# A change to a kernel

A Trainium2 kernel in Tile for eight cores. Each change is traced through the code before it is run; then its result is given, and at the end why.

## The inputs

From the reference program:

~~~python
kernel_name = 'mk_decoder_preln_d1_seqx_r4_38d478'
~~~

The reference program's inputs, by name, type and shape, before any split over the cores:

~~~text
x: bfloat16 [4, 512, 512]
ctx_1024: bfloat16 [4, 512, 256]
L0_attn_W_DKV_w: bfloat16 [128, 512]
L0_attn_W_DKV_b: bfloat16 [128]
L0_attn_W_UK_w: bfloat16 [2048, 128]
L0_attn_W_UK_b: bfloat16 [2048]
L0_attn_W_UV_w: bfloat16 [2048, 128]
L0_attn_W_UV_b: bfloat16 [2048]
L0_attn_W_KR_w: bfloat16 [64, 128]
L0_attn_W_KR_b: bfloat16 [64]
L0_attn_W_DQ_w: bfloat16 [384, 512]
L0_attn_W_DQ_b: bfloat16 [384]
L0_attn_W_UQ_w: bfloat16 [2048, 384]
L0_attn_W_UQ_b: bfloat16 [2048]
L0_attn_W_QR_w: bfloat16 [64, 128]
L0_attn_W_QR_b: bfloat16 [64]
L0_attn_W_O_w: bfloat16 [512, 2048]
L0_attn_W_O_b: bfloat16 [512]
L0_xattn_Wq: bfloat16 [128, 256]
L0_xattn_bq: bfloat16 [128]
L0_xattn_Wk: bfloat16 [128, 256]
L0_xattn_bk: bfloat16 [128]
L0_ffn_router_w: bfloat16 [8, 512]
L0_ffn_wg: bfloat16 [8, 512, 352]
L0_ffn_wu: bfloat16 [8, 512, 352]
L0_ffn_wd: bfloat16 [8, 352, 512]
L0_ffn_sg: bfloat16 [512, 704]
L0_ffn_su: bfloat16 [512, 704]
L0_ffn_sd: bfloat16 [704, 512]
~~~

## The kernel

This version passes the check below.

~~~python
import concourse.bass as bass
import concourse.tile as tile
from concourse import mybir
F32 = mybir.dt.float32
BF = mybir.dt.bfloat16
F16 = mybir.dt.float16
F32R = mybir.dt.float32r
ALU = mybir.AluOpType
ACT = mybir.ActivationFunctionType
AX = mybir.AxisListType
ALL8 = ("core_a", "core_b", "hbm")
BATCH = ("core_a", "core_b")
NH = 16
E, H = 8, 352
HS = 704
def input_shard_spec():
    return {
        "x": (BATCH, None, None),
        "ctx_1024": (BATCH, None, None),
        "L0_attn_W_UV_w": (ALL8, None),
        "L0_attn_W_UV_b": (ALL8,),
        "L0_attn_W_O_w": (None, ALL8),
    }
def kernel(tc, ins, outs):
    nc = tc.nc
    out = outs[0]
    I = {k.replace("L0_attn_", "").replace("L0_xattn_", "x").replace("L0_ffn_", "f"): v for k, v in ins.items()}
    from contextlib import ExitStack
    with ExitStack() as es:
        es.enter_context(nc.allow_non_contiguous_dma(reason="small bias columns"))
        sb = es.enter_context(tc.sbuf_pool(name="sb", bufs=1))
        wk = es.enter_context(tc.sbuf_pool(name="wk", bufs=2))
        ps = es.enter_context(tc.psum_pool(name="ps", bufs=2))
        off_pe = nc.tensor.snap((nc.tensor.partition_id() % 2) * 256)
        half_pl = nc.gpsimd.snap(nc.gpsimd.partition_id() % 2)
        wuq = sb.tile([128, NH, 384], BF, name="wuq", tag="wq")
        wuk = sb.tile([128, NH, 128], BF, name="wuk", tag="wuk")
        wuv = sb.tile([128, 2, 128], BF, name="wuv")
        wo = sb.tile([128, 4, 256], BF, name="wo")
        bq = sb.tile([128, NH], BF, name="bq")
        bv = sb.tile([128, 2], BF, name="bv")
        xraw = sb.tile([128, 4, 512], BF, name="xraw", tag="r4a")
        ctx = sb.tile([128, 4, 256], BF, name="ctx", tag="ctx")
        wdkv = sb.tile([128, 512], BF, name="wdkv")
        wdq = sb.tile([128, 3, 512], BF, name="wdq", tag="wdq")
        xbb = sb.tile([128, 2], BF, name="xbb")
        bo = sb.tile([128, 512], BF, name="bo")
        xwq = sb.tile([128, 256], BF, name="xwq")
        xwk = sb.tile([128, 256], BF, name="xwk")
        rw = sb.tile([8, 512], BF, name="rw")
        def pcol(v):
            return v[:].rearrange("(c p) -> p c", p=128)
        UQ = I["W_UQ_w"][:, :].rearrange("(h p) c -> p h c", p=128)
        UK = I["W_UK_w"][:, :].rearrange("(h p) c -> p h c", p=128)
        X = I["x"][0, :, :].rearrange("(t p) d -> p t d", p=128)
        bcol = sb.tile([128, 8], F32, name="bcol")
        nc.sync.dma_start(out=xraw[:, 0:2], in_=X[:, 0:2])
        nc.sync.dma_start(out=xraw[:, 2:4], in_=X[:, 2:4])
        nc.gpsimd.dma_start(out=bcol[:, 0:1], in_=pcol(I["W_DKV_b"]))
        nc.gpsimd.dma_start(out=bcol[:, 1:4], in_=pcol(I["W_DQ_b"]))
        nc.sync.dma_start(out=wdkv[:], in_=I["W_DKV_w"][:, :])
        nc.sync.dma_start(out=wdq[:], in_=I["W_DQ_w"][:, :].rearrange("(c p) d -> p c d", p=128))
        nc.sync.dma_start(out=wuk[:], in_=UK)
        nc.scalar.dma_start(out=bq[:], in_=pcol(I["W_UQ_b"]))
        nc.sync.dma_start(out=wuq[:, 0:4], in_=UQ[:, 0:4])
        nc.sync.dma_start(out=wo[:], in_=I["W_O_w"][:, :].rearrange("(c p) d -> p c d", p=128))
        nc.sync.dma_start(out=wuv[:], in_=I["W_UV_w"][:, :].rearrange("(h p) c -> p h c", p=128))
        nc.sync.dma_start(out=bv[:], in_=pcol(I["W_UV_b"]))
        nc.sync.dma_start(out=wuq[:, 4:8], in_=UQ[:, 4:8])
        nc.sync.dma_start(out=wuq[:, 8:12], in_=UQ[:, 8:12])
        nc.sync.dma_start(out=wuq[:, 12:16], in_=UQ[:, 12:16])
        nc.sync.dma_start(out=bo[:], in_=I["W_O_b"][:].partition_broadcast(128))
        nc.sync.dma_start(out=ctx[:], in_=I["ctx_1024"][0, :, :].rearrange("(t p) d -> p t d", p=128))
        nc.sync.dma_start(out=xwq[:], in_=I["xWq"][:, :])
        nc.sync.dma_start(out=xwk[:], in_=I["xWk"][:, :])
        nc.sync.dma_start(out=xbb[:, 0:1], in_=pcol(I["xbq"]))
        nc.sync.dma_start(out=xbb[:, 1:2], in_=pcol(I["xbk"]))
        nc.sync.dma_start(out=rw[:], in_=I["frouter_w"][:, :])
        sg = sb.tile([128, 4, HS], BF, name="sg")
        su = sb.tile([128, 4, HS], BF, name="su")
        sd = sb.tile([128, 6, 512], BF, name="sd")
        nc.sync.dma_start(out=sg[:], in_=I["fsg"][:, :].rearrange("(c p) h -> p c h", p=128))
        nc.sync.dma_start(out=su[:], in_=I["fsu"][:, :].rearrange("(c p) h -> p c h", p=128))
        nc.sync.dma_start(out=sd[:, 0:5, :], in_=I["fsd"][0:640, :].rearrange("(c p) d -> p c d", p=128))
        nc.sync.dma_start(out=sd[0:64, 5, :], in_=I["fsd"][640:704, :])
        EW = 2 * 4 * H + 3 * 512
        we = {}
        def load_expert(e, tag):
            w = sb.tile([128, EW], BF, name=f"we{e}", tag=tag)
            nc.sync.dma_start(out=w[:, 0:4 * H].rearrange("p (c h) -> p c h", c=4), in_=I["fwg"][e].rearrange("(c p) h -> p c h", p=128))
            nc.sync.dma_start(out=w[:, 4 * H:8 * H].rearrange("p (c h) -> p c h", c=4), in_=I["fwu"][e].rearrange("(c p) h -> p c h", p=128))
            nc.sync.dma_start(out=w[:, 8 * H:8 * H + 1024].rearrange("p (c d) -> p c d", c=2), in_=I["fwd"][e, 0:256, :].rearrange("(c p) d -> p c d", p=128))
            nc.sync.dma_start(out=w[0:96, 8 * H + 1024:], in_=I["fwd"][e, 256:352, :])
            we[e] = w
        for e in range(E - 1):
            load_expert(e, f"we{e}")
        idf = sb.tile([128, 128], F32, name="idf")
        nc.gpsimd.memset(idf[:], 0.0)
        nc.gpsimd.affine_select(out=idf[:], in_=idf[:], compare_op=ALU.not_equal, fill=1.0, base=0,
                                pattern=[[-1, 128]], channel_multiplier=1)
        idb = sb.tile([128, 128], BF, name="idb")
        nc.vector.tensor_copy(idb[:], idf[:])
        idh = sb.tile([128, 128], F16, name="idh")
        nc.vector.tensor_copy(idh[:], idf[:])
        ones = sb.tile([128, 128], F16, name="ones")
        nc.gpsimd.memset(ones[:], 1.0)
        nhalf = sb.tile([128, 4], F32, name="nhalf")
        nc.gpsimd.memset(nhalf[:], -0.5)
        def p_s():
            return ps.tile([128, 2, 512], F32, name="p_s", tag="s", bufs=2)
        def p_a():
            return ps.tile([128, 512], F32, name="p_a", tag="a", bufs=3)
        def p_t(dt):
            return ps.tile([128, 1024], dt, name="p_t", tag="t", bufs=1)
        mm = nc.tensor.matmul
        G8 = [list(range(8))]
        def ln_stats(srcs, name):
            nt = len(srcs)
            mv = sb.tile([128, nt, 2], F32, name=name + "_mv")
            ve = sb.tile([128, nt], F32, name=name + "_ve")
            rs = sb.tile([128, nt], F32, name=name + "_rs")
            for t, src in enumerate(srcs):
                st = wk.tile([128, 6], F32, name="bnst", bufs=4)
                nc.vector.bn_stats(out=st[:], in_=src)
                nc.vector.bn_aggr(out=mv[:, t, :], in_=st[:])
            nc.vector.tensor_scalar_add(ve[:], mv[:, :, 1], 1e-5)
            nc.gpsimd.tensor_tensor(out=rs[:], in0=ve[:], in1=nhalf[:, 0:nt], op=ALU.pow)
            return mv, rs
        ET = mybir.EngineType
        tiles = {}
        wdkvT = sb.tile([128, 4, 128], F32R, name="wdkvT", tag="wdkvT")
        wdqT = sb.tile([128, 4, 384], F32R, name="wdqT", tag="wdqT")
        xT = sb.tile([128, 4, 512], F32R, name="xT", tag="xT")
        cqT = sb.tile([128, 3, 256], F32R, name="cqT")
        ckvT = sb.tile([128, 512], F32R, name="ckvT")
        ckv = sb.tile([128, 4, 128], F16, name="ckv")
        qbs = sb.tile([128, NH], F32, name="qbs")
        scale = 1.0 / (128.0 ** 0.5)
        def st_wdkvT():
            pt = p_t(BF)
            for c in range(4):
                nc.tensor.transpose(pt[:, c * 128:(c + 1) * 128], wdkv[:, c * 128:(c + 1) * 128], idb[:])
            nc.scalar.copy(wdkvT[:].rearrange("p c k -> p (c k)"), pt[:, 0:512])
        def st_wdqT(g):
            pt = p_t(BF)
            for k in range(2):
                for j in range(3):
                    c = g * 2 + k
                    nc.tensor.transpose(pt[:, (k * 3 + j) * 128:(k * 3 + j + 1) * 128], wdq[:, j, c * 128:(c + 1) * 128], idb[:])
            nc.scalar.copy(wdqT[:, g * 2:g * 2 + 2, :].rearrange("p c k -> p (c k)"), pt[:, 0:768])
        def st_xn(t, mv, rs, mrs, k):
            xn = sb.tile([128, 512], F32, name=f"l1_n{t}", tag=f"xn{t}")
            if t % 2 == 0:
                nc.vector.tensor_scalar(out=xn[:], in0=xraw[:, t, :], scalar1=mv[:, k, 0:1], scalar2=rs[:, k:k + 1],
                                        op0=ALU.subtract, op1=ALU.mult)
            else:
                nc.scalar.activation(xn[:], xraw[:, t, :], ACT.Identity, bias=mrs[:, k:k + 1], scale=rs[:, k:k + 1])
            return xn
        def st_xT(t, xn):
            p = ps.tile([128, 512], F32, name="p_x", tag=("a" if t % 2 == 0 else "s"), bufs=(3 if t % 2 == 0 else 2))
            for c in range(4):
                nc.tensor.transpose(p[:, c * 128:(c + 1) * 128], xn[:, c * 128:(c + 1) * 128], idf[:])
            dst, srcp = xT[:, :, t * 128:(t + 1) * 128], p[:].rearrange("p (c q) -> p c q", c=4)
            if t % 2 == 0:
                nc.vector.tensor_copy(dst, srcp)
            else:
                nc.scalar.copy(dst, srcp)
        def st_cq(j):
            p = p_a()
            for c in range(4):
                mm(p[:, 0:256], lhsT=wdqT[:, c, j * 128:(j + 1) * 128], rhs=xT[:, c, bass.ds(off_pe, 256)], start=(c == 0), stop=(c == 3))
            nc.scalar.activation(cqT[:, j, :], p[:, 0:256], ACT.Identity, bias=bcol[:, 1 + j:2 + j])
        def st_ckv():
            p = ps.tile([128, 512], F32, name="p_x", tag="s", bufs=2)
            for c in range(4):
                mm(p[:], lhsT=wdkvT[:, c, :], rhs=xT[:, c, :], start=(c == 0), stop=(c == 3))
            nc.vector.tensor_scalar_add(ckvT[:], p[:], bcol[:, 0:1])
        def st_ckvn():
            p = ps.tile([128, 512], F32, name="p_x", tag="s", bufs=2)
            for t in range(4):
                nc.tensor.transpose(p[:, t * 128:(t + 1) * 128], ckvT[:, t * 128:(t + 1) * 128].bitcast(F32), idf[:])
            nc.scalar.copy(ckv[:].rearrange("p t k -> p (t k)"), p[:])
        def st_qb():
            p = p_a()
            for h in range(NH):
                mm(p[:, h:h + 1], lhsT=wuk[:, h, :], rhs=bq[:, h:h + 1], start=True, stop=True)
            nc.vector.tensor_scalar_mul(qbs[:], p[:, 0:NH], scale)
        def st_a(h):
            p = p_a()
            for c in range(3):
                mm(p[:, c * 128:(c + 1) * 128], lhsT=wuq[:, h, c * 128:(c + 1) * 128], rhs=wuk[:, h, :], start=True, stop=True)
            tiles["pA", h] = p
        def st_aev(h):
            p = tiles.pop(("pA", h))
            A = wk.tile([128, 384], F32R, name="A", bufs=4)
            if h % 2 == 0:
                nc.vector.tensor_copy(A[:], p[:, 0:384])
            else:
                nc.scalar.copy(A[:], p[:, 0:384])
            tiles["A", h] = A
        ctxT = sb.tile([128, 2, 512], BF, name="ctxT", tag="ctxT")
        xwT = sb.tile([128, 4, 128], BF, name="xwT")
        xqk = sb.tile([128, 2, 512], F32R, name="xqk")
        attT = sb.tile([128, 4, 512], F16, name="attT")
        def st_ctxT():
            nc.vector.tensor_copy(bcol[:, 4:6], xbb[:])
            pt = p_t(BF)
            for c in range(2):
                for t in range(4):
                    nc.tensor.transpose(pt[:, c * 512 + t * 128:c * 512 + (t + 1) * 128], ctx[:, t, c * 128:(c + 1) * 128], idb[:])
            nc.vector.tensor_copy(ctxT[:].rearrange("p c t -> p (c t)"), pt[:])
            pt = p_t(BF)
            for i, w in enumerate((xwq, xwk)):
                for c in range(2):
                    nc.tensor.transpose(pt[:, (i * 2 + c) * 128:(i * 2 + c + 1) * 128], w[:, c * 128:(c + 1) * 128], idb[:])
            nc.scalar.copy(xwT[:].rearrange("p c t -> p (c t)"), pt[:, 0:512])
        def st_xqk(i):
            p = p_a()
            for c in range(2):
                mm(p[:], lhsT=xwT[:, i * 2 + c, :], rhs=ctxT[:, c, :], start=(c == 0), stop=(c == 1))
            nc.scalar.activation(xqk[:, i, :], p[:], ACT.Identity, bias=bcol[:, 4 + i:5 + i])
        def st_xs(g):
            p = p_s()
            for k in range(2):
                m = g * 2 + k
                mm(p[:, k, :], lhsT=xqk[:, 0, m * 128:(m + 1) * 128], rhs=xqk[:, 1, :], start=True, stop=True)
            tiles["xs", g] = p
        def st_xt(g):
            P, _ = tiles.pop(("P", 100 + g))
            pt = p_t(F16)
            for n in range(4):
                for k in range(2):
                    nc.tensor.transpose(pt[:, n * 256 + k * 128:n * 256 + (k + 1) * 128], P[:, k, n * 128:(n + 1) * 128], idh[:])
            tiles["T", 100 + g] = pt
        def st_xev(g):
            pt = tiles.pop(("T", 100 + g))
            nc.vector.tensor_copy(attT[:, :, g * 256:(g + 1) * 256], pt[:].rearrange("p (n q) -> p n q", n=4))
        payB = sb.tile([128, 2 * 512 + 8], F16, name="payB")
        allB = sb.tile([128, 8, 2 * 512 + 8], F16, name="allB", tag="allB")
        woT = sb.tile([128, 2, 512], BF, name="woT", tag="ctx2")
        def st_woT():
            pt = p_t(BF)
            for h in range(2):
                for c in range(4):
                    nc.tensor.transpose(pt[:, h * 512 + c * 128:h * 512 + (c + 1) * 128], wo[:, c, h * 128:(h + 1) * 128], idb[:])
            nc.vector.tensor_copy(woT[:].rearrange("p h o -> p (h o)"), pt[:])
        def st_B(h):
            p = p_a()
            mm(p[:], lhsT=wuv[:, h, :], rhs=woT[:, h, :], start=True, stop=True)
            if h == 0:
                nc.scalar.copy(payB[:, h * 512:(h + 1) * 512], p[:])
            else:
                nc.vector.tensor_copy(payB[:, h * 512:(h + 1) * 512], p[:])
        def st_Bb():
            p = p_a()
            for c in range(4):
                for h in range(2):
                    mm(p[:, c:c + 1], lhsT=woT[:, h, c * 128:(c + 1) * 128], rhs=bv[:, h:h + 1], start=(h == 0), stop=(h == 1))
            nc.vector.tensor_copy(payB[:, 1024:1028], p[:, 0:4])
            nc.vector.tensor_tensor(out=payB[:, 1028:1032], in0=p[:, 0:4], in1=payB[:, 1024:1028], op=ALU.subtract)
        def st_Bsend():
            with tc.collective(replica_groups=G8, shared_outs=[allB[:]], sems=1) as cc:
                (sB,) = cc.sems
                cc.remote_dma_broadcast_einops(allB[:], payB[:], remote_sem=sB, repeat="R p f -> S p R f")
                cc.wait_inc(sB, 16, acquire=[allB[:]])
        obh = sb.tile([128, 2, 4], F16, name="obh")
        def st_obh():
            obs = sb.tile([128, 4], F32, name="obs")
            obp = sb.tile([128, 8, 4], F32, name="obp")
            nc.vector.tensor_tensor(out=obp[:], in0=allB[:, :, 1024:1028], in1=allB[:, :, 1028:1032], op=ALU.add)
            nc.vector.tensor_reduce(out=obs[:], in_=obp[:].rearrange("p r c -> p c r"), axis=AX.X, op=ALU.add)
            nc.vector.tensor_copy(obh[:, 0, :], obs[:])
            nc.vector.tensor_sub(obh[:, 1, :], obs[:], obh[:, 0, :])
        xbs = []
        def st_xb(t):
            xb = sb.tile([128, 512], F32, name=f"xb{t}", tag=f"xn{2 + t}")
            nc.gpsimd.tensor_tensor(out=xb[:], in0=xraw[:, bass.ds(half_pl * 2 + t, 1), :].rearrange("p a d -> p (a d)"), in1=bo[:], op=ALU.add)
            xbs.append(xb)
        UT = sb.tile([128, NH, 256], F16, name="UT", tag="xT")
        def st_q(h):
            p = p_a()
            A = tiles.pop(("A", h))
            for c in range(3):
                mm(p[:, 0:256], lhsT=A[:, c * 128:(c + 1) * 128], rhs=cqT[:, c, :], start=(c == 0), stop=(c == 2))
            qT = wk.tile([128, 256], F32R, name="qT", bufs=4)
            nc.scalar.activation(qT[:], p[:, 0:256], ACT.Identity, bias=qbs[:, h:h + 1], scale=scale)
            tiles["q", h] = qT
        def st_s(h):
            p = p_s()
            qT = tiles.pop(("q", h))
            for t in range(2):
                mm(p[:, t, :], lhsT=qT[:, t * 128:(t + 1) * 128], rhs=ckvT[:], start=True, stop=True)
            tiles["xs", h - 100] = p
        def st_soft(h):
            p = tiles.pop(("xs", h - 100))
            nmx = wk.tile([128, 2], F32, name="nmx", bufs=4)
            nc.vector.tensor_reduce(out=nmx[:], in_=p[:], axis=AX.X, op=ALU.max, negate=True)
            P = wk.tile([128, 2, 512], F16, name="P", bufs=5)
            den = wk.tile([128, 2], F32, name="den", bufs=4)
            for t in range(2):
                nc.scalar.activation(P[:, t, :], p[:, t, :], ACT.Exp, bias=nmx[:, t:t + 1], accum_out=den[:, t:t + 1])
            tiles["P", h] = (P, den)
        def st_norm(h):
            P, den = tiles["P", h]
            rden = wk.tile([128, 2], F32, name="rden", bufs=4)
            nc.vector.reciprocal(rden[:], den[:])
            for t in range(2):
                nc.gpsimd.tensor_scalar(out=P[:, t, :], in0=P[:, t, :], scalar1=rden[:, t:t + 1], scalar2=1.0, op0=ALU.mult, op1=ALU.mult)
        def st_t(h):
            P, _ = tiles.pop(("P", h))
            pt = p_t(F16)
            for n in range(4):
                for t in range(2):
                    nc.tensor.transpose(pt[:, n * 256 + t * 128:n * 256 + (t + 1) * 128], P[:, t, n * 128:(n + 1) * 128], idh[:])
            tiles["T", h] = pt
        def st_ev(h):
            PT = wk.tile([128, 4, 256], F16, name="PT", bufs=3)
            nc.vector.tensor_copy(PT[:].rearrange("p n q -> p (n q)"), tiles.pop(("T", h))[:])
            tiles["PT", h] = PT
        def st_u(h):
            PT = tiles.pop(("PT", h))
            p = p_a()
            for n in range(4):
                mm(p[:, 0:256], lhsT=ckv[:, n, :], rhs=PT[:, n, :], start=(n == 0), stop=(n == 3))
            tiles["U", h] = p
        def st_uev(h):
            nc.scalar.copy(UT[:, h, :], tiles.pop(("U", h))[:, 0:256])
        rwT = sb.tile([128, 4, 8], BF, name="rwT")
        def st_rwT():
            pt = p_t(BF)
            for c in range(4):
                nc.tensor.transpose(pt[:, c * 8:(c + 1) * 8], rw[:, c * 128:(c + 1) * 128], idb[0:8, 0:8])
            nc.scalar.copy(rwT[:].rearrange("p c e -> p (c e)"), pt[:, 0:32])
        x1 = sb.tile([128, 2, 512], F32, name="x1", tag="wdqT")
        x2 = sb.tile([128, 2, 512], F32, name="x2", tag="wuk")
        x1T = sb.tile([128, 4, 256], F16, name="x1T", tag="wdq")
        x2T = sb.tile([128, 4, 256], F16, name="x2T", tag="wdkvT")
        x2n = [None, None]
        pO = {}
        def st_o(t, h0, h1):
            if h0 == 0:
                if t == 0:
                    pO[0] = p_s()
            for h in range(h0, h1):
                r, hl = h // 2, h % 2
                mm(pO[0][:, t, :], lhsT=UT[:, h, t * 128:(t + 1) * 128], rhs=allB[:, r, hl * 512:(hl + 1) * 512], start=(h == 0), stop=False)
            if h1 == NH:
                for k in range(2):
                    for c in range(4):
                        mm(pO[0][:, t, c * 128:(c + 1) * 128], lhsT=obh[:, k, c:c + 1].to_broadcast([128, 128]), rhs=idh[:], start=False, stop=(k == 1 and c == 3))
                nc.vector.tensor_tensor(out=x1[:, t, :], in0=pO[0][:, t, :], in1=xbs[t][:], op=ALU.add)
        def ln_norm(src, t, tag):
            mv, rs = ln_stats([src], f"{tag}_{t}")
            xn = sb.tile([128, 512], F16, name=f"{tag}_n{t}", tag=f"xn{t}")
            nc.vector.tensor_scalar(out=xn[:], in0=src, scalar1=mv[:, 0, 0:1], scalar2=rs[:, 0:1], op0=ALU.subtract, op1=ALU.mult)
            return xn
        def ln_T(xn, t, xnT):
            pt = p_t(F16)
            for c in range(4):
                nc.tensor.transpose(pt[:, c * 128:(c + 1) * 128], xn[:, c * 128:(c + 1) * 128], idh[:])
            nc.scalar.copy(xnT[:, :, t * 128:(t + 1) * 128], pt[:, 0:512].rearrange("p (c q) -> p c q", c=4))
        def st_apply(t):
            p = p_a()
            for n in range(4):
                mm(p[:], lhsT=x1T[:, n, t * 128:(t + 1) * 128], rhs=attT[:, n, :], start=(n == 0), stop=(n == 3))
            nc.vector.tensor_tensor(out=x2[:, t, :], in0=p[:], in1=x1[:, t, :], op=ALU.add)
        with tc.manual_schedule(engines={ET.PE, ET.DVE, ET.Activation, ET.Pool}):
            def warm(n):
                pw = p_a()
                for i in range(n):
                    mm(pw[:, 0:128], lhsT=ones[:], rhs=ones[:], start=True, stop=True)
            warm(40)
            st01 = ln_stats([xraw[:, t, :] for t in (0, 1)], "l10")
            st23 = ln_stats([xraw[:, t, :] for t in (2, 3)], "l11")
            xn = {}
            for g, (mv, rs) in enumerate((st01, st23)):
                mrs = sb.tile([128, 2], F32, name=f"l1_mrs{g}")
                nc.vector.scalar_tensor_tensor(out=mrs[:], in0=mv[:, :, 0], scalar=-1.0, in1=rs[:], op0=ALU.mult, op1=ALU.mult)
                for k in range(2):
                    xn[2 * g + k] = st_xn(2 * g + k, mv, rs, mrs, k)
                if g == 0:
                    st_wdkvT()
                    st_xT(0, xn[0])
                    st_xT(1, xn[1])
            warm(10)
            st_wdqT(0)
            warm(10)
            st_wdqT(1)
            st_xT(2, xn[2])
            st_xT(3, xn[3])
            warm(8)
            st_ckv()
            for j in range(3):
                st_cq(j)
            st_qb()
            for h in range(3):
                st_a(h)
                st_aev(h)
                if h == 0:
                    st_q(0)
            st_ckvn()
            items = list(range(8)) + [100, 101] + list(range(8, NH))
            n_it = len(items)
            def at(j):
                return items[j] if 0 <= j < n_it else None
            heads = list(range(NH))
            nq = na = 0
            na = 3
            nq = 1
            st_q(1)
            nq = 2
            for i in range(n_it + 4):
                it = at(i)
                if it is not None:
                    if it < 100:
                        st_s(it)
                    else:
                        st_xs(it - 100)
                if at(i - 3) is not None:
                    if at(i - 3) < 100:
                        st_t(at(i - 3))
                    else:
                        st_xt(at(i - 3) - 100)
                if at(i - 4) is not None and at(i - 4) < 100:
                    st_u(at(i - 4))
                if it is not None and it < 100 and it + 2 < NH:
                    st_q(it + 2)
                if it is not None and it < 100 and it + 3 < NH:
                    st_a(it + 3)
                if it is not None:
                    st_soft(it)
                if at(i - 1) is not None:
                    st_norm(at(i - 1))
                if at(i - 3) is not None:
                    if at(i - 3) < 100:
                        st_ev(at(i - 3))
                    else:
                        st_xev(at(i - 3) - 100)
                if at(i - 4) is not None and at(i - 4) < 100:
                    st_uev(at(i - 4))
                if it is not None and it < 100 and it + 3 < NH:
                    st_aev(it + 3)
                if i == 0:
                    st_woT()
                if i == 1:
                    st_B(0)
                    st_B(1)
                    st_Bb()
                if i == 2:
                    st_Bsend()
                if i == 5:
                    st_ctxT()
                    st_rwT()
                if i == 6:
                    st_xqk(0)
                if i == 7:
                    st_xqk(1)
                if i == 14:
                    st_xb(0)
                if i == 15:
                    st_xb(1)
                if i == 17:
                    st_obh()
                if i == 18:
                    st_o(0, 0, 6)
                if i == 19:
                    st_o(0, 6, 12)
                if i == 20:
                    st_o(1, 0, 6)
                if i == 21:
                    st_o(0, 12, 15)
            st_o(0, 15, 16)
            a0 = ln_norm(x1[:, 0, :], 0, "l2")
            st_o(1, 6, 16)
            a1 = ln_norm(x1[:, 1, :], 1, "l2")
            ln_T(a0, 0, x1T)
            st_apply(0)
            x2n[0] = ln_norm(x2[:, 0, :], 0, "l3")
            ln_T(a1, 1, x1T)
            st_apply(1)
            x2n[1] = ln_norm(x2[:, 1, :], 1, "l3")
            ln_T(x2n[0], 0, x2T)
            ln_T(x2n[1], 1, x2T)
        load_expert(E - 1, "wq")
        def ew(e):
            w = we[e]
            return (w[:, 0:4 * H].rearrange("p (c h) -> p c h", c=4), w[:, 4 * H:8 * H].rearrange("p (c h) -> p c h", c=4),
                    w[:, 8 * H:].rearrange("p (c d) -> p c d", c=3))
        gate = sb.tile([128, 2, E], F32, name="gate")
        for t in range(2):
            p = p_a()
            for c in range(4):
                mm(p[:, 0:8], lhsT=x2T[:, c, t * 128:(t + 1) * 128], rhs=rwT[:, c, :], start=(c == 0), stop=(c == 3))
            nm = wk.tile([128, 1], F32, name="nm")
            nc.vector.tensor_reduce(out=nm[:], in_=p[:, 0:8], axis=AX.X, op=ALU.max, negate=True)
            ex = wk.tile([128, 8], F32, name="ex")
            sm = wk.tile([128, 1], F32, name="sm")
            nc.scalar.activation(ex[:], p[:, 0:8], ACT.Exp, bias=nm[:], accum_out=sm[:])
            rsm = wk.tile([128, 1], F32, name="rsm")
            nc.vector.reciprocal(rsm[:], sm[:])
            gs = wk.tile([128, 8], F32, name="gs")
            nc.vector.tensor_scalar_mul(gs[:], ex[:], rsm[:])
            top = wk.tile([128, 8], F32, name="top")
            nc.vector.max(out=top[:], in_=gs[:])
            mk = wk.tile([128, 8], F32, name="mk")
            dm = wk.tile([128, 1], F32, name="dm")
            nc.vector.scalar_tensor_tensor(out=mk[:], in0=gs[:], scalar=top[:, 1:2], in1=gs[:], op0=ALU.is_ge, op1=ALU.mult, accum_out=dm[:])
            dm2 = wk.tile([128, 1], F32, name="dm2")
            nc.vector.tensor_scalar_add(dm2[:], dm[:], 1e-20)
            rdm = wk.tile([128, 1], F32, name="rdm")
            nc.vector.reciprocal(rdm[:], dm2[:])
            nc.vector.tensor_scalar_mul(gate[:, t, :], mk[:], rdm[:])
        def ffn_half(wgt, wut, nh, tag):
            chunks = [(o, min(128, nh - o)) for o in range(0, nh, 128)]
            act = wk.tile([128, len(chunks), 256], BF, name="act", tag="act", bufs=2)
            for j, (o, n) in enumerate(chunks):
                p = p_a()
                for i, w in enumerate((wgt, wut)):
                    for c in range(4):
                        mm(p[0:n, i * 256:(i + 1) * 256], lhsT=w[:, c, o:o + n], rhs=x2T[:, c, :], start=(c == 0), stop=(c == 3))
                sl = wk.tile([128, 256], BF, name="sl", bufs=3)
                nc.scalar.activation(sl[0:n, :], p[0:n, 0:256], ACT.Silu)
                nc.vector.tensor_tensor(out=act[0:n, j, :], in0=p[0:n, 256:512], in1=sl[0:n, :], op=ALU.mult)
            return act, chunks
        acc = x2
        a, chunks = ffn_half(sg, su, HS, "sh")
        p = p_s()
        for t in range(2):
            for j, (o, n) in enumerate(chunks):
                mm(p[:, t, :], lhsT=a[0:n, j, t * 128:(t + 1) * 128], rhs=sd[0:n, j, :], start=(j == 0), stop=(j == len(chunks) - 1))
            nc.vector.tensor_tensor(out=acc[:, t, :], in0=p[:, t, :], in1=acc[:, t, :], op=ALU.add)
        res = sb.tile([128, 2, 512], BF, name="res", tag="r4a")
        for e in range(E):
            wge, wue, wde = ew(e)
            a, chunks = ffn_half(wge, wue, H, "ex")
            p = p_s()
            for t in range(2):
                for j, (o, n) in enumerate(chunks):
                    mm(p[:, t, :], lhsT=a[0:n, j, t * 128:(t + 1) * 128], rhs=wde[0:n, j, :], start=(j == 0), stop=(j == len(chunks) - 1))
                dst = res if e == E - 1 else acc
                nc.vector.scalar_tensor_tensor(out=dst[:, t, :], in0=p[:, t, :], scalar=gate[:, t, e:e + 1], in1=acc[:, t, :], op0=ALU.mult, op1=ALU.add)
        every = sb.tile([128, 8, 1024], BF, name="every", tag="allB")
        with tc.collective(replica_groups=G8, shared_outs=[every[:]], sems=1) as cc:
            (s,) = cc.sems
            cc.remote_dma_broadcast_einops(every[:], res[:].rearrange("p t d -> p (t d)"), remote_sem=s, repeat="R p f -> S p R f")
            cc.wait_inc(s, 16, acquire=[every[:]])
        nc.sync.dma_start(out=out[:, :, :].rearrange("b (h t p) d -> p (b h) t d", h=2, t=2),
                          in_=every[:].rearrange("p r (t d) -> p r t d", t=2))
~~~

## The check

Each version is built for the chip and then run in the instruction-level simulator with its race detector on. The run must end, and the outputs must be finite and agree with the reference within bounds. A version can fail by a data race, a semaphore race, a deadlock, NaN or inf, wrong values, a read of memory that it has not written, or a refusal by the build. The simulator fills memory that was never written with NaN and refuses most reads of bytes that still belong to an earlier tile. Tile gives a tile its slot at its first write; tiles of one tag take their slots in the order in which the code first writes them, while other ready work may be reordered; a deadlock over slots is found when the kernel is built. The race detector takes semaphore waits and drains, with what follows from them, as order. Queue order serves between TensorE's matmuls and transposes, except in the row-tile case below; on another engine it does not order a compute instruction's write after an earlier compute instruction's read, whatever the distance. It also counts as data races, when nothing orders them, two engines on one PSUM bank and 32-partition quadrant, reads included; two matmuls from different row tiles of one tiling mode into one bank and quadrant; and two Pool instructions in which different Q7 cores both read or both write the same 16 partitions, the cores being counted from each operand's start partition. A wait on an engine's compute instruction covers its earlier compute instructions. Most reads of SBUF or PSUM bytes last written under another tensor's name are refused, padding included.

## Change 1, to the kernel above

~~~diff
--- before.py
+++ after.py
@@ -60,12 +60,12 @@
         nc.gpsimd.dma_start(out=bcol[:, 1:4], in_=pcol(I["W_DQ_b"]))
         nc.sync.dma_start(out=wdkv[:], in_=I["W_DKV_w"][:, :])
         nc.sync.dma_start(out=wdq[:], in_=I["W_DQ_w"][:, :].rearrange("(c p) d -> p c d", p=128))
+        nc.sync.dma_start(out=wo[:], in_=I["W_O_w"][:, :].rearrange("(c p) d -> p c d", p=128))
+        nc.scalar.dma_start(out=bv[:], in_=pcol(I["W_UV_b"]))
+        nc.sync.dma_start(out=wuv[:], in_=I["W_UV_w"][:, :].rearrange("(h p) c -> p h c", p=128))
         nc.sync.dma_start(out=wuk[:], in_=UK)
         nc.scalar.dma_start(out=bq[:], in_=pcol(I["W_UQ_b"]))
         nc.sync.dma_start(out=wuq[:, 0:4], in_=UQ[:, 0:4])
-        nc.sync.dma_start(out=wo[:], in_=I["W_O_w"][:, :].rearrange("(c p) d -> p c d", p=128))
-        nc.sync.dma_start(out=wuv[:], in_=I["W_UV_w"][:, :].rearrange("(h p) c -> p h c", p=128))
-        nc.sync.dma_start(out=bv[:], in_=pcol(I["W_UV_b"]))
         nc.sync.dma_start(out=wuq[:, 4:8], in_=UQ[:, 4:8])
         nc.sync.dma_start(out=wuq[:, 8:12], in_=UQ[:, 8:12])
         nc.sync.dma_start(out=wuq[:, 12:16], in_=UQ[:, 12:16])
@@ -99,9 +99,7 @@
         nc.gpsimd.affine_select(out=idf[:], in_=idf[:], compare_op=ALU.not_equal, fill=1.0, base=0,
                                 pattern=[[-1, 128]], channel_multiplier=1)
         idb = sb.tile([128, 128], BF, name="idb")
-        nc.vector.tensor_copy(idb[:], idf[:])
         idh = sb.tile([128, 128], F16, name="idh")
-        nc.vector.tensor_copy(idh[:], idf[:])
         ones = sb.tile([128, 128], F16, name="ones")
         nc.gpsimd.memset(ones[:], 1.0)
         nhalf = sb.tile([128, 4], F32, name="nhalf")
@@ -142,22 +140,19 @@
                 nc.tensor.transpose(pt[:, c * 128:(c + 1) * 128], wdkv[:, c * 128:(c + 1) * 128], idb[:])
             nc.scalar.copy(wdkvT[:].rearrange("p c k -> p (c k)"), pt[:, 0:512])
         def st_wdqT(g):
-            pt = p_t(BF)
+            pt = ps.tile([128, 2048], BF, name="p_w", tag="s", bufs=2)
             for k in range(2):
                 for j in range(3):
                     c = g * 2 + k
                     nc.tensor.transpose(pt[:, (k * 3 + j) * 128:(k * 3 + j + 1) * 128], wdq[:, j, c * 128:(c + 1) * 128], idb[:])
             nc.scalar.copy(wdqT[:, g * 2:g * 2 + 2, :].rearrange("p c k -> p (c k)"), pt[:, 0:768])
-        def st_xn(t, mv, rs, mrs, k):
+        def st_xn(t, mv, rs, k):
             xn = sb.tile([128, 512], F32, name=f"l1_n{t}", tag=f"xn{t}")
-            if t % 2 == 0:
-                nc.vector.tensor_scalar(out=xn[:], in0=xraw[:, t, :], scalar1=mv[:, k, 0:1], scalar2=rs[:, k:k + 1],
-                                        op0=ALU.subtract, op1=ALU.mult)
-            else:
-                nc.scalar.activation(xn[:], xraw[:, t, :], ACT.Identity, bias=mrs[:, k:k + 1], scale=rs[:, k:k + 1])
+            nc.vector.tensor_scalar(out=xn[:], in0=xraw[:, t, :], scalar1=mv[:, k, 0:1], scalar2=rs[:, k:k + 1],
+                                    op0=ALU.subtract, op1=ALU.mult)
             return xn
         def st_xT(t, xn):
-            p = ps.tile([128, 512], F32, name="p_x", tag=("a" if t % 2 == 0 else "s"), bufs=(3 if t % 2 == 0 else 2))
+            p = p_a()
             for c in range(4):
                 nc.tensor.transpose(p[:, c * 128:(c + 1) * 128], xn[:, c * 128:(c + 1) * 128], idf[:])
             dst, srcp = xT[:, :, t * 128:(t + 1) * 128], p[:].rearrange("p (c q) -> p c q", c=4)
@@ -339,16 +334,15 @@
         pO = {}
         def st_o(t, h0, h1):
             if h0 == 0:
-                if t == 0:
-                    pO[0] = p_s()
+                pO[t] = p_s()
             for h in range(h0, h1):
                 r, hl = h // 2, h % 2
-                mm(pO[0][:, t, :], lhsT=UT[:, h, t * 128:(t + 1) * 128], rhs=allB[:, r, hl * 512:(hl + 1) * 512], start=(h == 0), stop=False)
+                mm(pO[t][:, 0, :], lhsT=UT[:, h, t * 128:(t + 1) * 128], rhs=allB[:, r, hl * 512:(hl + 1) * 512], start=(h == 0), stop=False)
             if h1 == NH:
                 for k in range(2):
                     for c in range(4):
-                        mm(pO[0][:, t, c * 128:(c + 1) * 128], lhsT=obh[:, k, c:c + 1].to_broadcast([128, 128]), rhs=idh[:], start=False, stop=(k == 1 and c == 3))
-                nc.vector.tensor_tensor(out=x1[:, t, :], in0=pO[0][:, t, :], in1=xbs[t][:], op=ALU.add)
+                        mm(pO[t][:, 0, c * 128:(c + 1) * 128], lhsT=obh[:, k, c:c + 1].to_broadcast([128, 128]), rhs=idh[:], start=False, stop=(k == 1 and c == 3))
+                nc.vector.tensor_tensor(out=x1[:, t, :], in0=pO[t][:, 0, :], in1=xbs[t][:], op=ALU.add)
         def ln_norm(src, t, tag):
             mv, rs = ln_stats([src], f"{tag}_{t}")
             xn = sb.tile([128, 512], F16, name=f"{tag}_n{t}", tag=f"xn{t}")
@@ -369,26 +363,23 @@
                 pw = p_a()
                 for i in range(n):
                     mm(pw[:, 0:128], lhsT=ones[:], rhs=ones[:], start=True, stop=True)
-            warm(40)
+            warm(34)
+            nc.vector.tensor_copy(idb[:], idf[:])
+            nc.vector.tensor_copy(idh[:], idf[:])
             st01 = ln_stats([xraw[:, t, :] for t in (0, 1)], "l10")
             st23 = ln_stats([xraw[:, t, :] for t in (2, 3)], "l11")
+            st_wdkvT()
+            st_wdqT(0)
+            st_wdqT(1)
             xn = {}
             for g, (mv, rs) in enumerate((st01, st23)):
-                mrs = sb.tile([128, 2], F32, name=f"l1_mrs{g}")
-                nc.vector.scalar_tensor_tensor(out=mrs[:], in0=mv[:, :, 0], scalar=-1.0, in1=rs[:], op0=ALU.mult, op1=ALU.mult)
                 for k in range(2):
-                    xn[2 * g + k] = st_xn(2 * g + k, mv, rs, mrs, k)
+                    xn[2 * g + k] = st_xn(2 * g + k, mv, rs, k)
+                st_xT(2 * g, xn[2 * g])
+                st_xT(2 * g + 1, xn[2 * g + 1])
                 if g == 0:
-                    st_wdkvT()
-                    st_xT(0, xn[0])
-                    st_xT(1, xn[1])
-            warm(10)
-            st_wdqT(0)
-            warm(10)
-            st_wdqT(1)
-            st_xT(2, xn[2])
-            st_xT(3, xn[3])
-            warm(8)
+                    st_woT()
+                    warm(8)
             st_ckv()
             for j in range(3):
                 st_cq(j)
@@ -396,58 +387,49 @@
             for h in range(3):
                 st_a(h)
                 st_aev(h)
-                if h == 0:
+                if h == 1:
                     st_q(0)
+            st_q(1)
+            st_B(0)
+            st_B(1)
+            st_Bb()
+            st_Bsend()
             st_ckvn()
             items = list(range(8)) + [100, 101] + list(range(8, NH))
             n_it = len(items)
             def at(j):
                 return items[j] if 0 <= j < n_it else None
-            heads = list(range(NH))
-            nq = na = 0
-            na = 3
-            nq = 1
-            st_q(1)
-            nq = 2
             for i in range(n_it + 4):
-                it = at(i)
-                if it is not None:
-                    if it < 100:
-                        st_s(it)
+                it, i1, i3, i4 = at(i), at(i - 1), at(i - 3), at(i - 4)
+                own = it is not None and it < 100
+                if own:
+                    st_s(it)
+                elif it is not None:
+                    st_xs(it - 100)
+                if own and it + 2 < NH:
+                    st_q(it + 2)
+                if i4 is not None:
+                    if i4 < 100:
+                        st_ev(i4)
+                        st_u(i4)
+                        st_uev(i4)
                     else:
-                        st_xs(it - 100)
-                if at(i - 3) is not None:
-                    if at(i - 3) < 100:
-                        st_t(at(i - 3))
+                        st_xev(i4 - 100)
+                if own and it + 3 < NH:
+                    st_a(it + 3)
+                    if (it + 3) % 2 == 1:
+                        st_aev(it + 3)
+                if i3 is not None:
+                    if i3 < 100:
+                        st_t(i3)
                     else:
-                        st_xt(at(i - 3) - 100)
-                if at(i - 4) is not None and at(i - 4) < 100:
-                    st_u(at(i - 4))
-                if it is not None and it < 100 and it + 2 < NH:
-                    st_q(it + 2)
-                if it is not None and it < 100 and it + 3 < NH:
-                    st_a(it + 3)
+                        st_xt(i3 - 100)
                 if it is not None:
                     st_soft(it)
-                if at(i - 1) is not None:
-                    st_norm(at(i - 1))
-                if at(i - 3) is not None:
-                    if at(i - 3) < 100:
-                        st_ev(at(i - 3))
-                    else:
-                        st_xev(at(i - 3) - 100)
-                if at(i - 4) is not None and at(i - 4) < 100:
-                    st_uev(at(i - 4))
-                if it is not None and it < 100 and it + 3 < NH:
+                if i1 is not None:
+                    st_norm(i1)
+                if own and it + 3 < NH and (it + 3) % 2 == 0:
                     st_aev(it + 3)
-                if i == 0:
-                    st_woT()
-                if i == 1:
-                    st_B(0)
-                    st_B(1)
-                    st_Bb()
-                if i == 2:
-                    st_Bsend()
                 if i == 5:
                     st_ctxT()
                     st_rwT()
~~~

### Trace

1. Hunks in order.
 - DMA list: `wo`, `bv`, `wuv` loads move ahead of `wuk`; `bv` moves to the scalar queue.
 - `idb` and `idh` copies leave the setup and enter the scheduled block after `warm(34)`.
 - `st_wdqT`: its PSUM tile goes from tag `t` to tag `s`, `[128, 2048]` BF.
 - `st_xn`: always on vector, `mrs` gone. `st_xT`: always `p_a()`.
 - `st_o`: one `p_s()` tile per `t`, bank 0 of each.
 - Prologue: transposes reordered, `st_woT` joins it, `warm` counts change.
 - Before the loop: `st_q(0)` after `h == 1`, then `st_q(1)`, `st_B`, `st_Bb`, `st_Bsend`.
 - Loop: `st_ev`, `st_u`, `st_uev` all run for `i4`; `st_ev` no longer follows `st_t` in its own trip; odd `st_aev` moves earlier. The `i == 5` block stays as context.

2. DMA list. The three loads have the same sources and destinations. `bcol`, `bq` and `bv` are tiles of their own, and no tag is shared with `wo` or `wuv`. The scalar queue is a legal issuer for a plain DMA without a cast. `wuq` (tag `wq`) is still first written before `load_expert(E - 1, "wq")`. Closed.

3. Identity copies. Who reads `idb` before it is written? The first reader is `st_wdkvT()`, after `nc.vector.tensor_copy(idb[:], idf[:])` in code. `idf` comes from Pool code before the block. `warm` reads only `ones`. The first reader of `idh` is in the loop. Closed by the position of the two copies.

4. `st_wdqT` tile: 2048 BF elements are 4096 bytes, two banks, as a `p_s` slot is (2 x 512 x 4 bytes). PSUM banks: `s` 2 x 2, `a` 3 x 1, `t` 1 x 1, eight in all. Six transposes write 768 elements, 1536 bytes, all within the first bank. `nc.scalar.copy` reads 0:768, all written. The two calls take the two `s` slots, each freed by its own copy on scalar. Closed.

5. `st_xn` and `st_xT`. The vector form subtracts the mean and multiplies by `rs`, the same normalisation as the removed activation. `mrs` has no remaining reader. `st_xT` takes one `a` slot each, evacuated by vector (even `t`) or scalar (odd `t`) inside the function. Vector order in the prologue: `idb`, `idh`, statistics, `xn[0]`, `xn[1]`, the `xT` copy for 0, the `woT` copy, `xn[2]`, `xn[3]`, the `xT` copy for 2. Each waits only on PE or Pool work that is earlier in code. `st_woT` takes the one `t` slot after `st_wdkvT`'s scalar copy has freed it. Closed.

6. `st_o`. Trip 18 takes an `s` slot for `pO[0]`, trip 20 another for `pO[1]`. The last score tile is written at trip 17 and read by `st_soft` at trip 17, so both slots become free. The next `p_s()` is in the shared FFN, after both `x1` additions. `start=(h == 0)` clears bits in each tile's own bank; the later `start=False` matmuls accumulate there. `UT[:, 15]` is written by `st_uev(15)` at trip 21, before `st_o(0, 15, 16)`. Closed.

7. Block before the loop. `A` has four buffers: `A0`, `A1`, `A2` are live, `st_q(0)` pops `A0` after `A1` exists, and `st_q(1)` pops `A1`. `st_q(2)` comes at trip 0. `payB` is written by `st_B` and `st_Bb` before `st_Bsend`. `allB` is read at trip 17 onward behind `acquire=[allB[:]]`. Closed.

8. Loop, `a` slots. In trip 0: `st_q(2)` one slot, read by its scalar activation; `st_a(3)` one slot, then `st_aev(3)` at once. In trip 1: `st_a(4)` holds a slot until `st_aev(4)` at the end of the trip, with no other `p_a` between. In trip 4: `st_q(6)`, `st_u(0)`, `st_a(7)`, each evacuated in order. Closed with three slots.

9. Loop, `t` slot (`bufs=1`). Does each new `p_t` come after the evacuation of the earlier one?
 - Trip 3: `i3` = 0, `st_t(0)` takes the slot; `tiles["T", 0]` is left unread.
 - Trip 4: `i4` = 0, `st_ev(0)` reads it on vector, then `st_t(1)` takes the slot.
 - Trip 5: `st_ev(1)`, then `i3` = 2, `st_t(2)` takes the slot. Its only reader is `st_ev(2)`, which the code places in trip 6.
 - End of trip 5: `if i == 5:` calls `st_ctxT()`, whose `pt = p_t(BF)` needs the same single slot.

10. Following trip 5. The ctx transposes on PE write the new `pt`, so they need the release of `T[2]`. That release needs `st_ev(2)`, `nc.vector.tensor_copy(PT..., tiles.pop(("T", h))[:])`, on vector. In vector's code order, `st_ctxT` comes first: `nc.vector.tensor_copy(ctxT[:]..., pt[:])` sits at the end of trip 5, and `st_ev(2)` in trip 6. The ctx copy waits for the ctx transposes. So: ctx transposes wait for `st_ev(2)`; `st_ev(2)` is behind the ctx copy; the ctx copy waits for the ctx transposes. That is a cycle.

11. Can the vector engine take `st_ev(2)` ahead of the ctx copy? The loop is inside `tc.manual_schedule(engines={ET.PE, ET.DVE, ET.Activation, ET.Pool})`, which names both DVE and PE, so the written order is taken as those engines' order. Can the ctx tile take the slot before `T[2]`? No: tiles of one tag are first written in code order, and `st_t(2)` is written first. In the version before the change `st_ev(at(i - 3))` ran inside the trip that called `st_t`, so the slot was already free when `i == 5` was reached; moving `st_ev` to `i4` removed that.

12. Remaining places. `st_rwT` at trip 5 takes the same slot and stands behind the same cycle. The cross-attention items pass through `st_xt` at trips 11 and 12 and `st_xev` one trip later, always before the next `st_t`. `P` with five buffers spans four trips, `qT` with four spans three, `PT` is used up in its trip. No other `p_t` falls inside the loop. These places add no fault.

13. Weighing. One fault was found: the single `t` slot held by `T[2]` across the end of trip 5, where `st_ctxT` asks for it ahead of the only instruction that would free it. It is independent of timing, and a cycle over slots is found when the kernel is built, before any value is computed. The remaining doubt is whether the manual schedule would let DVE reorder. The forecast is a deadlock at trip 5.

Verdict before the run: it deadlocks (chance of passing: 5 in 100).

### Result

The version deadlocked.

~~~text
concourse.bass_interp.DeadlockException: Deadlock detected!
Tile every_1822 (needed by I-1823, InstRemoteDMABroadcastHostgenTriggerAnt from kernel.py::525) is waiting for a slot of tag 'allB' of pool 'sb' (bufs=1); all of that tag's slots are held by allB_210.
Tile p_t_643 (needed by I-644, InstMatmult from kernel.py::205) is waiting for a slot of tag 't' of pool 'ps' (bufs=1); all of that tag's slots are held by p_t_621.
Tile we7_1311 (needed by I-1312, InstDMACopy from kernel.py::90) is waiting for a slot of tag 'wq' of pool 'sb' (bufs=1); all of that tag's slots are held by wuq_107.
If the tiles on a line above must be live at the same time, raise bufs= for their tag or give some of them another tag.
Core 0, ins I-645, InstMatmult from kernel.py::205 deadlocked waiting for instruction I-644, InstMatmult from kernel.py::205 to start in instruction I-645
Core 0, ins I-646, InstMatmult from kernel.py::205 deadlocked waiting for instruction I-644, InstMatmult from kernel.py::205 to start in instruction I-646
Core 0, ins I-648, InstMatmult from kernel.py::205 deadlocked waiting for instruction I-646, InstMatmult from kernels/tile_own_0
~~~

## Trying a fix

Steps 9 to 11 found this fault: `p_t_643`, needed by I-644, fits the first `pt` of `st_ctxT`, and `p_t_621` fits `T[2]`, holding tag `t` (bufs=1). The `allB` and `wq` lines are followers. The ctx block must run between `st_ev(1)` and `st_t(2)`.

~~~diff
--- before.py
+++ after.py
@@ -420,4 +420,7 @@
                     if (it + 3) % 2 == 1:
                         st_aev(it + 3)
+                if i == 5:
+                    st_ctxT()
+                    st_rwT()
                 if i3 is not None:
                     if i3 < 100:
@@ -431,7 +434,4 @@
                 if own and it + 3 < NH and (it + 3) % 2 == 0:
                     st_aev(it + 3)
-                if i == 5:
-                    st_ctxT()
-                    st_rwT()
                 if i == 6:
                     st_xqk(0)
~~~

In trip 5 `st_ev(1)` empties the `t` slot before the three extra tiles, each evacuated in its own function before `st_t(2)`. The change's late `st_ev` stays. `st_a(8)` holds one `a` slot meanwhile, but the block takes none of that tag, and `st_xqk` still comes later. Recounting `s`, `a`, `A`, `P` and `qT` shows no other tile requested ahead of its release. What remains is a race or value fault that the build stop hid. Chance of passing: 90 in 100.

The patched version passed the check.

The run confirms that emptying the `t` slot before the `st_ctxT` tiles ask for it removes the deadlock, with the late `st_ev` kept and no race or wrong value found; the patched version was not run on a chip. The patch cures the fault. It gives up the block's place at the end of trip 5: its transposes now precede `st_t(2)` on PE, and its copies precede `st_soft(5)`. No other place needs mending. The word "must" in the try is too strict: in trip 6 the slot is also empty between `st_ev(2)` and `st_t(3)`, which is still ahead of `st_xqk(0)`. That place was not run.

## Why change 1 failed

The deciding rule: same-tag tiles are first written in code order, as the check says, and a slot is freed only after its tile's readers. With one slot, the first tile's reader must therefore not stand, in an engine order that is kept, behind an instruction that waits for the second tile.

In the first kernel the same `st_ctxT` was safe because `st_ev(at(i - 3))` ran in the trip of its `st_t`.

On a chip. The build stops while the instructions are being ordered, so no program exists and nothing reaches a chip.

The trace in hindsight. Steps 9 to 11 decided it: the slot held by `T[2]` at the end of trip 5, the vector order that puts the ctx copy before `st_ev(2)`, and the written order kept by the manual schedule.

Step 12 is false in "`qT` with four spans three". Heads 8 and 9 are written by `st_q` in trips 6 and 7 and read by `st_s` in trips 10 and 11, because items 100 and 101 fall between, so they span five trips. Four buffers still suffice, since trips 8 and 9 write no `qT`. Two more sentences are inexact without changing the outcome. Step 5 says that the vector work waits only on PE or Pool work, but the statistics and `xn` also wait for the DMA into `xraw`. Step 7 calls `A0`, `A1` and `A2` live together, but `st_q(0)` reads `A0` before `st_a(2)` in PE order, so `A0` is done before `A2` is written.

The doubt left in step 13, whether DVE could be reordered, is settled by the result. The trace named no second fault, and the pass of the patched version shows none.

To carry over. When a change delays the read of a tile, list every tile of the same tag that is asked for between its write and the delayed read, one-off calls such as `if i == 5:` included. If the slots run out before that read, check whether the reader stands behind an instruction that waits for one of those tiles.
